# A change to a kernel

A Trainium2 kernel in raw Bass. Each change is traced through the code before it is run; then its result is given, and at the end why.

## The inputs

The reference program's inputs, by name, type and shape:

~~~text
L0_attn_x: float32 [2, 1024, 128]
L0_attn_wq: float32 [1024, 128]
L0_attn_wk: float32 [1024, 128]
L0_attn_wv: float32 [1024, 128]
L0_attn_wo: float32 [128, 1024]
L0_ffn_router_w: float32 [128, 8]
L0_ffn_router_b: float32 [8]
L0_ffn_w1: float32 [8, 128, 256]
L0_ffn_b1: float32 [8, 256]
L0_ffn_w2: float32 [8, 256, 128]
L0_ffn_b2: float32 [8, 128]
L1_attn_qkv: float32 [384, 128]
L1_attn_wo: float32 [128, 128]
L1_ffn_fast_b: float32 [16, 16]
L1_ffn_w_fc: float32 [512, 128]
L1_ffn_w_proj: float32 [128, 512]
L1_ffn_u: float32 [512, 16]
L1_ffn_v: float32 [16, 128]
L1_ffn_gate: float32 []
~~~

## The kernel

This version passes the check below. Parts that the changes do not touch are left out, as marked.

~~~python
# ... lines 1 to 3 stand in the diff
from concourse import mybir
F32 = mybir.dt.float32
BF16 = mybir.dt.bfloat16
U32 = mybir.dt.uint32
ALU = mybir.AluOpType
ACT = mybir.ActivationFunctionType
AX = mybir.AxisListType
P = 128
B, S, D = 2, 1024, 128
T = B * S
NT = T // P
ST = S // P
BANK = 512
TPB = BANK // P
NB = T // BANK
HEADS = 16
# ... lines 20 to 22 left out
DH1 = D // HEADS
HPG = 4
G1 = HEADS // HPG
E, TOPK, F0 = 8, 2, 256
CAP = -(-T * TOPK * 5 // (E * 4))
FC0 = F0 // P
UNITS = FC0 * NB
F1 = 512
FC1 = F1 // P
# ... lines 32 to 40 stand in the diff
PARTS = 3
STACK = PARTS * PARTS * DH1
KIB = 1024
REGION = 160
C_IDENT, C_CAUSAL, C_UPPER, C_IOTA, C_END = 0, 128, 256, 384, 392
# ... lines 46 to 53 left out
def rotary_table():
    inv = (1.0 / np.float32(10000.0) ** (np.arange(0, DH1, 2, dtype=np.float32) / np.float32(DH1))).astype(np.float32)
    angle = np.arange(S, dtype=np.float32)[None, :] * inv[:, None]
# ... lines 57 to 68 stand in the diff
        self.rounds = []
        self.at_step = [[] for _ in range(self.n + 8)]
# ... lines 71 to 78 left out
        for step in range(self.n + 8):
            if 2 <= step < self.n + 2:
                c, b, qt, h = self.items[step - 2]
# ... lines 82 to 84 left out
            if project:
                c, at = divmod(step, self.per)
                for c2, b2, start in ((c, 1, 1), (c + 1, 0, self.per // B + 1)):
# ... lines 88 to 93 stand in the diff
    def add(self, step, what, args, engines):
        for e in engines:
# ... lines 96 to 101 stand in the diff
        return 0 <= i < self.n and self.items[i][3] == self.heads - 1
    def split_number(self, c, b, what, j):
        return ((c * B + b) - 1) * 4 + what * 2 + j
    def projected(self, c, b, what, j, engine):
        return next(n for w, args, n in self.rounds if w == "P" and args == (c, b, what, j))[engine]
    def projection(self, c, b, what, j):
        return next(r for r, (w, args, _) in enumerate(self.rounds) if w == "P" and args == (c, b, what, j))
# ... lines 109 to 119 left out
def build(nc, x, w0, wo0, router_w, router_b, w1, b1, w2, b2, wl1, wo1, fast_bT, w_fc, w_proj, uT, v, gate,
          consts, rotary, out):
    with ExitStack() as ctx:
        def sb(name, shape, dt=F32):
            return ctx.enter_context(nc.sbuf_tensor(name, shape, dt))
        def sem(name):
            return ctx.enter_context(nc.semaphore(name))
        region_at = -(-nc.sbuf_base // 64) * 64
        sb("region", [P, (REGION * KIB + region_at - nc.sbuf_base) // 4 + 8])
        def at(kib, name, shape, dt=F32):
            return nc.alloc_sbuf_tensor_at(name, shape, dt, offset=region_at + kib * KIB)
# ... lines 131 to 135 left out
        V0 = at(112, "V0", [P, B, ST, P])
        PT0 = at(120, "PT0", [P, 2, HPC, S])
# ... lines 138 to 144 stand in the diff
        lg, ex, top, before, wgt, sel0, sel1, keep = (router[:, n, :, :] for n in range(8))
        idx = at(52, "idx", [P, NT, 8], U32)
        selb = at(53, "selb", [P, NT, E], BF16)
        beforeb = at(54, "beforeb", [P, NT, E], BF16)
# ... lines 149 to 161 stand in the diff
        xn = at(148, "xn", [P, NT, D])
        relu = at(0, "relu", [P, FC1, T])
        X = sb("X", [P, NT, D])
        xnT = sb("xnT", [P, T])
# ... lines 166 to 176 left out
        ident = cst[:, C_IDENT:C_IDENT + P]
# ... lines 178 to 182 left out
        nmax = sb("nmax", [P, 4])
        scratch = sb("scratch", [1, 3])
# ... lines 185 to 191 stand in the diff
        rbs = sb("rbs", [1, E])
# ... lines 193 to 199 stand in the diff
        uTs = sb("uTs", [RANK, F1])
        vs = sb("vs", [RANK, D])
# ... lines 202 to 210 left out
        split = nc.dram_tensor("split", (2, PARTS, D, T), BF16, kind="Internal").ap()
        factors = nc.dram_tensor("factors", (CH0 * B, HPC, S), F32, kind="Internal").ap()
        pS = [ctx.enter_context(nc.psum_tensor(f"pS{i}", [P, 2 * BANK], F32)) for i in range(2)]
        pT = [ctx.enter_context(nc.psum_tensor(f"pT{i}", [P, BANK], F32)) for i in range(TBANKS)]
        pO = ctx.enter_context(nc.psum_tensor("pO", [P, BANK], F32))
        bank = [pS[0][:, 0:BANK], pS[0][:, BANK:2 * BANK], pS[1][:, 0:BANK], pS[1][:, BANK:2 * BANK],
                pT[0][:, :], pT[1][:, :], pT[2][:, :], pO[:, :]]
        ld_x, ld_c = sem("ld_x"), sem("ld_c")
        ld_w0, ld_w = sem("ld_w0"), sem("ld_w")
        ld_rot = sem("ld_rot")
        ld_half = [sem("ld_half0"), sem("ld_half1")]
        ld_w1 = [sem("ld_w1_0"), sem("ld_w1_1")]
        ld_w2 = [sem("ld_w2_0"), sem("ld_w2_1")]
# ... lines 224 to 228 left out
        yn_ready = [sem(f"yn_ready{k}") for k in range(5)]
        x_added = [sem(f"x_added{k}") for k in range(5)]
        xn_ready = [sem(f"xn_ready{k}") for k in range(5)]
        tr_done = [sem(f"tr_done{k}") for k in range(5)]
        xnT_ready = [sem(f"xnT_ready{k}") for k in range(5)]
        y_done = [sem(f"y_done{k}") for k in range(5)]
        dens_inverted, turned, turned_copied, factors_out, factors_in, rescaled = (sem(n) for n in ("dens_inverted", "turned", "turned_copied", "factors_out", "factors_in", "rescaled"))
        split_step, wide_ready, ld_wo1 = sem("split_step"), sem("wide_ready"), sem("ld_wo1")
        names = ["s", "mx", "z", "p", "t", "cp_act", "cp_dve", "rd1", "rd", "o", "rs", "n"]
# ... lines 238 to 246 stand in the diff
        rank_done = sem("rank_done")
# ... lines 248 to 254 stand in the diff
        w1e_done, w2e_done, we_ready = sem("w1e_done"), sem("w2e_done"), sem("we_ready")
# ... lines 256 to 261 stand in the diff
            for j in range(NB):
                sp.dma_start(X[:, j * TPB:(j + 1) * TPB, :],
                             x[j * BANK:(j + 1) * BANK, :].rearrange("(n p) d -> p n d", p=P)).then_inc(ld_x, 16)
# ... lines 265 to 305 left out
            for c in range(CH0):
# ... lines 307 to 309 left out
                if c + 1 < CH0:
                    sp.wait_ge(A[0]["t"], plan.projection(c, 1, 2, 1) + 1)
                    sp.dma_start(w0s[:, :, :], w0[c + 1, :, :, :]).then_inc(ld_w0, 16)
                spread(2 * c)
                if c + 1 < CH0:
# ... lines 315 to 351 stand in the diff
                             X[:, j * TPB:(j + 1) * TPB, :]).then_inc(stored, 16)
            sp.wait_ge(stored, 16 * NB)
        @block.gpsimd
        def _(pool):
            def powers(k):
                for what, j in stage_order(k):
                    if what == "y moments":
                        power_of(k, 0, j)
                    if what == "y norm":
                        t = slice(j * TPB, (j + 1) * TPB)
                        pool.wait_ge(yn_ready[k], j + 1)
                        pool.tensor_tensor(X[:, t, :], X[:, t, :], yn[:, j % 2, :, :], ALU.add).then_inc(x_added[k], 1)
                    if what == "x moments":
                        power_of(k, 1, j)
            def power_of(k, w, j):
                r = rstd[:, w, j * TPB:(j + 1) * TPB]
                pool.wait_ge(var[w][k], j + 1)
                pool.tensor_tensor(r, r, power[:, :], ALU.pow).then_inc(rst[w][k], 1)
# ... lines 370 to 411 left out
            for half in range(CH0 * B):
# ... lines 413 to 417 left out
                values = attnT[:, half % B, half // B, :]
                pool.wait_ge(A[0]["n"], (half + 1) * ST)
# ... lines 420 to 430 stand in the diff
        def _(act):
            def copies_T(k):
                for j in range(NB):
                    act.wait_ge(tr_done[k], j + 1)
                    nc.scalar.copy(xnT[:, j * BANK:(j + 1) * BANK], bank[4 + j]).then_inc(xnT_ready[k], 1)
            def projected(a, args, p):
# ... lines 437 to 446 left out
                elif what == 1:
                    nc.scalar.copy(Kh[0:DH0, b, 0, cols], p[0:DH0, :])
                    i = nc.scalar.copy(Kh[DH0:P, b, 1, cols], p[DH0:P, :])
# ... lines 450 to 455 stand in the diff
            def attention(k):
                a, plan = A[k], L[k]
                PT = PT0 if k == 0 else PT1
                def rounds_out(i):
                    for r in plan.at_step[i]:
                        what, args, copies = plan.rounds[r]
                        if "act" not in copies:
                            continue
# ... lines 464 to 469 stand in the diff
                        if g >= 2:
                            act.wait_ge(a["o"], g - 1)
                        nc.scalar.copy(PT[:, g % 2, h, k0 * P:(k0 + nk) * P], pT[r % TBANKS][:, 0:nk * P])\
                            .then_inc(a["cp_act"], 1)
                def exponential(i):
                    if i < plan.n:
                        _, b, qt, h = plan.items[i]
# ... lines 477 to 490 left out
                        nc.scalar.activation(probs[:, i % NPROB, 0:n], src[:, 0:n], ACT.Exp,
                                             bias=nmax[:, i % 4:i % 4 + 1], scale=-1.0,
                                             accum_out=total).then_inc(a["p"], 1)
                for i in range(plan.n + QUEUED + 1):
# ... lines 495 to 497 left out
                        exponential(i)
                        rounds_out(i)
# ... lines 500 to 505 stand in the diff
                projected(A[0], L[0].rounds[r][1], pT[r % TBANKS][:, :])
            attention(0)
            act.wait_ge(lowA_done, 1)
            nc.scalar.activation(lowA[:, :], bank[4][0:RANK, 0:D], ACT.Copy, scale=gates[:, 0:1]).then_inc(lowA_ready, 1)
            act.wait_ge(w1e_done, 1)
            nc.scalar.copy(w1e[:, :], bank[5]).then_inc(we_ready, 1)
            act.wait_ge(w2e_done, 1)
            nc.scalar.copy(w2e[:, :, :], bank[6]).then_inc(we_ready, 1)
# ... lines 514 to 568 stand in the diff
                nc.scalar.copy(xnT[:, j * BANK:(j + 1) * BANK], bank[4 + j % 2]).then_inc(xnT_ready[3], 1)
                for f in range(FC1 + 1):
                    if f < FC1:
                        u = j * FC1 + f
                        act.wait_ge(fc_done, u + 1)
                        nc.scalar.activation(relu[:, f, j * BANK:(j + 1) * BANK], bank[6 + f % 2], ACT.Relu).then_inc(relu_ready, 1)
# ... lines 575 to 579 left out
        def _(dve):
            def moments(k, w, j, tile):
                for n in range(j * TPB, (j + 1) * TPB):
                    i = nc.vector.bn_stats(stats[:, w, n, :], tile(n))
                i.then_inc(st[w][k], 1)
                dve.wait_ge(st[w][k], 2 * j + 1)
                for n in range(j * TPB, (j + 1) * TPB):
                    i = nc.vector.bn_aggr(mv[:, w, n, :], stats[:, w, n, :])
                i.then_inc(st[w][k], 1)
                dve.wait_ge(st[w][k], 2 * j + 2)
                nc.vector.tensor_scalar_add(rstd[:, w, j * TPB:(j + 1) * TPB], mv[:, w, j * TPB:(j + 1) * TPB, 1], EPS)\
                    .then_inc(var[w][k], 1)
            def norm(k, w, j, tile, to, done):
                dve.wait_ge(rst[w][k], j + 1)
                for n in range(j * TPB, (j + 1) * TPB):
                    i = nc.vector.tensor_scalar(to(n), tile(n), mv[:, w, n, 0:1], rstd[:, w, n:n + 1],
                                                ALU.subtract, ALU.mult)
                i.then_inc(done, 1)
            def norm_stage(k, y, y_ready):
                for what, j in stage_order(k):
                    if what == "y moments":
                        y_ready(j)
                        moments(k, 0, j, y)
                    if what == "y norm":
                        if j >= 2:
                            dve.wait_ge(x_added[k], j - 1)
                        norm(k, 0, j, y, lambda n: yn[:, j % 2, n % TPB, :], yn_ready[k])
                    if what == "x moments":
                        if k > 0:
                            dve.wait_ge(x_added[k], j + 1)
                        else:
                            dve.wait_ge(ld_x, 16 * (j + 1))
                        moments(k, 1, j, lambda n: X[:, n, :])
                    if what == "x norm":
                        norm(k, 1, j, lambda n: X[:, n, :], lambda n: xn[:, n, :], xn_ready[k])
# ... lines 615 to 628 left out
            def copy_turned(half):
                dve.wait_ge(turned, half + 1)
# ... lines 631 to 636 stand in the diff
                def outputs(g):
# ... lines 638 to 683 left out
                for i in range(plan.n + QUEUED + 2):
# ... lines 685 to 694 left out
                    if i < plan.n:
# ... lines 696 to 701 stand in the diff
                            continue
# ... lines 703 to 728 left out
            nc.vector.tensor_scalar(half_down[:, :], wsc[:, :], -0.5, None, ALU.mult).then_inc(q_d, 1)
# ... lines 730 to 732 left out
                return lambda j: dve.wait_ge(y_done[k], j + 1)
# ... lines 734 to 741 stand in the diff
            dve.wait_ge(r_, 1)
            nc.vector.tensor_tensor(lg, logits,
                                    m1[:, :].rearrange("p (n o) -> p n o", o=1).to_broadcast([P, NT, E]),
                                    ALU.subtract).then_inc(r_, 1)
# ... lines 746 to 781 left out
            nc.vector.tensor_tensor(wgt, wgt, keep, ALU.mult).then_inc(wgt_ready, 1)
            dve.wait_ge(wgt_ready, 1)
            for j in range(NB):
# ... lines 785 to 830 stand in the diff
            norm_stage(4, y_tile, y_ready(4))
        @block.tensor
        def _(pe):
# ... lines 834 to 840 left out
            def project(args, p):
                _, b, what, j = args
# ... lines 843 to 845 left out
                for t in range(TPB):
# ... lines 847 to 852 stand in the diff
                if half >= 1:
                    pe.wait_ge(turned_copied, half)
# ... lines 855 to 881 left out
            def attention(k):
                a, plan = A[k], L[k]
                def scores(i):
# ... lines 885 to 888 left out
                    if k == 0 and i % (plan.per // B) == 0:
                        if i == 0:
                            for e2 in ("act", "dve"):
                                pe.wait_ge(a["cp_" + e2], plan.projected(c, b, 1, 1, e2))
# ... lines 893 to 900 stand in the diff
                        if c0 >= c1:
                            continue
                        last = c1 == qt + 1
                        if k == 0:
# ... lines 905 to 914 stand in the diff
                    else:
                        nc.tensor.matmul(pS[i % 2][:, (off + qt) * P:(off + qt + 1) * P], identb[:, :], causalb[:, :],
                                         start=False, stop=True).then_inc(a["s"], 1)
                for i in range(plan.n + QUEUED + 1):
# ... lines 919 to 925 left out
                    if i < plan.n + 2:
                        if i >= 2:
                            pe.wait_ge(a["p"], i - 1)
                        for r in plan.at_step[i]:
                            what, args, copies = plan.rounds[r]
# ... lines 931 to 933 left out
                            if what == "P":
# ... lines 935 to 940 stand in the diff
                                    m = nc.tensor.transpose(pT[r % TBANKS][:, kt * P:(kt + 1) * P],
# ... lines 942 to 981 left out
            pe.wait_ge(xnT_ready[1], NB)
            for n in range(NT):
                nc.tensor.matmul(bank[4][:, n * E:(n + 1) * E], xnT[:, n * P:(n + 1) * P], rws[:, :],
# ... lines 985 to 1012 stand in the diff
            pe.wait_ge(wgt_ready, 1)
# ... lines 1014 to 1017 left out
            for n in range(NT):
                if n % TPB == 0:
                    pe.wait_ge(wgT_ready, n // TPB + 1)
                m = nc.tensor.matmul(bank[4 + n // TPB][:, (n % TPB) * P:(n % TPB + 1) * P], wgT[:, n * P:(n + 1) * P],
# ... lines 1022 to 1059 stand in the diff
            pe.wait_ge(ld_wo1, 16)
            for n in range(NT):
# ... lines 1062 to 1113 left out
    args = [nc.dram_tensor(f"in_{n}", a.shape, mybir.dt.from_np(a.dtype), kind="ExternalInput").ap() for n, a in arrays.items()]
# ... lines 1115 to 1118 left out
~~~

## The check

Each version is built for the chip and then run in the instruction-level simulator with its race detector on. The run must end, and the outputs must be finite and agree with the reference within bounds. A version can fail by a data race, a semaphore race, a deadlock, NaN or inf, wrong values, a read of memory that it has not written, or a refusal by the build. The simulator fills memory that was never written with NaN and refuses most reads of bytes that still belong to an earlier tile. The race detector takes semaphore waits and drains, with what follows from them, as order. Queue order serves between TensorE's matmuls and transposes, except in the row-tile case below; on another engine it does not order a compute instruction's write after an earlier compute instruction's read, whatever the distance. It also counts as data races, when nothing orders them, two engines on one PSUM bank and 32-partition quadrant, reads included; two matmuls from different row tiles of one tiling mode into one bank and quadrant; and two Pool instructions in which different Q7 cores both read or both write the same 16 partitions, the cores being counted from each operand's start partition. A wait on an engine's compute instruction covers its earlier compute instructions. Most reads of SBUF or PSUM bytes last written under another tensor's name are refused, padding included.

## Change 1, to the kernel above

~~~diff
--- before.py
+++ after.py
@@ -1,3 +1,4 @@
+import collections
 from contextlib import ExitStack
 import numpy as np
 import concourse.bass as bass
@@ -32,9 +33,9 @@
 RANK = 16
 NPROB = 3
 TBANKS = 3
-PROJ1 = (0, 1, 2, 3, 6, 7)
+PROJ1 = (6, 7, 2, 3)
 QUEUED = 4
-NMASK = 4
+NMASK = 3
 EPS = 1e-5
 MASKED = -1e30
 F32R = mybir.dt.float32r
@@ -57,12 +58,23 @@
     cos, sin = np.cos(angle), np.sin(angle)
     cos8, sin8 = np.concatenate([cos, cos]), np.concatenate([-sin, sin])
     return np.ascontiguousarray(np.stack([np.tile(cos8, (HEADS, 1)), np.tile(sin8, (HEADS, 1))], 1), np.float32)
+NORM_STEPS = {1: ("ym", 2), 2: ("ym", 3), 4: ("yn", 2), 5: ("yn", 3), 7: ("xm", 2), 8: ("xm", 3), 10: ("xn", 2), 11: ("xn", 3)}
+ROTATE_STEPS = {38: ("cos", 2), 39: ("cos", 3), 41: ("add", 2), 42: ("add", 3), 44: ("left", 2, 0), 47: ("left", 2, 1),
+                53: ("left", 3, 0), 57: ("left", 3, 1)}
+PART_STEPS = {43: (2, 0), 46: (2, 1), 51: (3, 0), 55: (3, 1)}
+SECOND_BATCH = collections.defaultdict(list)
+for _j in (2, 3):
+    SECOND_BATCH[11 + _j].append(("N", _j))
+    for _what in range(5):
+        SECOND_BATCH[16 + 2 * ((_j - 2) * 5 + _what)].append(("Q", (_j, _what)))
 class Attention:
     def __init__(self, heads, turns, copies, project):
         self.heads = heads
         tiles = list(range(ST)) if heads > 2 else [t + h * (ST // 2) for t in range(ST // 2) for h in range(2)]
         order = [(0, qt) for qt in tiles] + [(1, qt) for qt in reversed(tiles)]
         self.order = [(c, b, qt) for c in range(turns) for b, qt in order]
+        if heads > 2:
+            self.order = [(c, b, qt) for b in range(B) for c in range(turns) for qt in (tiles if c % 2 == 0 else reversed(tiles))]
         self.items = [(c, b, qt, h) for c, b, qt in self.order for h in range(heads)]
         self.n = len(self.items)
         self.per = self.n // turns
@@ -88,6 +100,9 @@
                     u, odd = divmod(at - start, 2)
                     if 0 <= u < 6 and not odd and c2 < turns:
                         self.project(step, c2, b2, u)
+            if not project:
+                for r, args in SECOND_BATCH[step]:
+                    self.add(step, r, args, ["act"])
             self.done_by.append(dict(self.copied))
     def project(self, step, c, b, u):
         self.add(step, "P", (c, b, u // 2, u % 2), ["act", "dve"] if (c, b) == (0, 0) and u // 2 < 2 else ["act"])
@@ -96,6 +111,10 @@
             self.copied[e] += 1
         self.at_step[step].append(len(self.rounds))
         self.rounds.append((what, args, {e: self.copied[e] for e in engines}))
+    def side(self, what, args):
+        return next(r for r, (w, a, _) in enumerate(self.rounds) if (w, a) == (what, args))
+    def side_copied(self, what, args):
+        return self.rounds[self.side(what, args)][2]["act"]
     def group(self, i):
         return i // self.heads
     def ends_group(self, i):
@@ -138,7 +157,7 @@
         raw = at(156, "raw", [P, 2, BANK])
         probs = at(136, "probs", [P, NPROB, S])
         yn = at(136, "yn", [P, 2, TPB, D])
-        hT = at(0, "hT", [P, 2, FC0, T])
+        hT = at(0, "hT", [P, 2, FC0, S])
         acc = at(32, "acc", [P, NT, D])
         wgT = at(40, "wgT", [E, T])
         router = at(48, "router", [P, 8, NT, E])
@@ -149,13 +168,17 @@
         attn1T = at(0, "attn1T", [P, B, G1, S])
         V1 = at(32, "V1", [P, NT, P])
         Zb = at(40, "Zb", [P, NMASK, S], BF16)
-        Sm = at(48, "Sm", [P, NMASK, S])
-        cs = at(56, "cs", [P, 2, S])
+        Sm = at(46, "Sm", [P, NMASK, S])
+        parts1 = at(58, "parts1", [P, PARTS, S], BF16)
         QS = at(64, "QS", [P, B, HPG, S], BF16)
         KS = at(80, "KS", [P, B, HPG, S], BF16)
-        rot = at(96, "rot", [P, 8, S])
+        rot = [at(96, "rot0", [P, 4, S]), at(16, "rot1", [P, 4, S])]
         PT1 = at(96, "PT1", [P, 2, HPG, S])
-        parts = at(136, "parts", [P, 2, PARTS, S], BF16)
+        parts0 = at(136, "parts0", [P, 2, PARTS, S], BF16)
+        yn2 = at(132, "yn2", [P, 2, TPB, D])
+        cos = at(148, "cos", [P, S])
+        sin = at(156, "sin", [P, S])
+        xn2 = at(152, "xn2", [P, ST, D])
         rdb = at(128, "rdb", [P, 2, P])
         rs = at(129, "rs", [P, 2, P])
         wo1s = at(130, "wo1s", [P, G1, D])
@@ -185,7 +208,6 @@
         m1 = sb("m1", [P, NT])
         idxf = sb("idxf", [P, NT, TOPK])
         gsum = sb("gsum", [P, NT])
-        wcol = sb("wcol", [P, 2, NT])
         w0s = sb("w0s", [P, 3, P])
         wo0s = sb("wo0s", [P, CH0, D])
         rws = sb("rws", [P, E])
@@ -193,7 +215,6 @@
         w1s = sb("w1s", [P, 2, F0])
         w2s = sb("w2s", [P, 2, FC0, D])
         b1s = sb("b1s", [P, E, FC0])
-        b1e = sb("b1e", [P, 2, FC0])
         b2s = sb("b2s", [E, D])
         wl1s = sb("wl1s", [P, 5, P])
         fbs = sb("fbs", [RANK, RANK])
@@ -238,9 +259,8 @@
         A = [{n: sem(f"a{k}_{n}") for n in names} for k in range(2)]
         proj1, proj1_copied = sem("proj1"), sem("proj1_copied")
         pO_cleared = sem("pO_cleared")
-        rope, rope_sin, part_a, part_v, part_stored = sem("rope"), sem("rope_sin"), sem("part_a"), sem("part_v"), [sem("part_stored0"), sem("part_stored1")]
+        rope_cos, rope_sin, rope_done, part_a, part_v, part_stored = sem("rope_cos"), sem("rope_sin"), sem("rope_done"), sem("part_a"), sem("part_v"), sem("part_stored")
         ld_stack = [sem("ld_stack0"), sem("ld_stack1")]
-        b1_ready = sem("b1_ready")
         lg_done = sem("lg_done")
         r_ = sem("router_step")
         ex_ready = sem("ex_ready")
@@ -248,7 +268,6 @@
         wgt_ready = sem("wgt_ready")
         wgT_done, wgT_ready = sem("wgT_done"), sem("wgT_ready")
         b2_done = sem("b2_done")
-        wcol_ready = sem("wcol_ready")
         up_done, h_ready, down_done, added = sem("up_done"), sem("h_ready"), sem("down_done"), sem("added")
         q_d, q_p = sem("scales_ready"), sem("quant_step")
         lowA_done, lowA_ready = sem("lowA_done"), sem("lowA_ready")
@@ -256,6 +275,15 @@
         fc_done, relu_ready, sq_ready = sem("fc_done"), sem("relu_ready"), sem("sq_ready")
         stored = sem("stored")
         L = [Attention(HPC, CH0, ["act", "dve"], True), Attention(HPG, G1, ["act"], False)]
+        per_batch = FC0 * S // BANK
+        def split_step_of(i, j):
+            return 2 * j + i + 1 if i < 2 else 2 * i + j + 1
+        def down_bank(m, j):
+            return 4 + j + (2 * (m % 2) if m < E else 0)
+        def part_of(i):
+            return parts0[:, i, :, :] if i < 2 else parts1[:, :, :]
+        def rotated(i, swapped):
+            return rot[i // 2][:, 2 * (i % 2) + swapped, :]
         block = ctx.enter_context(nc.Block())
         @block.sync
         def _(sp):
@@ -315,37 +343,46 @@
                     halves(c + 1, 0)
             spread(B * CH0 - 1)
             sp.wait_ge(y_done[1], NB)
-            sp.dma_start(cs[:, :, :], rotary).then_inc(ld_rot, 16)
             sp.dma_start(wo1s[:, :, :], wo1).then_inc(ld_wo1, 16)
-            with sp.Fori(0, E // 2 - 1) as t:
-                for e in range(2):
-                    sp.wait_ge(up_done, (t * 2 + e) * UNITS + UNITS)
-                    sp.dma_start(w1s[:, e, :], w1[bass.ds(t * 2 + 2 + e, 1), :, :].rearrange("o p f -> p (o f)")).then_inc(ld_w1[e], 16)
-                    sp.wait_ge(down_done, (t * 2 + e) * NB + NB)
-                    sp.dma_start(w2s[:, e, :, :], w2[bass.ds(t * 2 + 2 + e, 1), :, :].rearrange("o (c p) d -> p (o c) d", p=P)).then_inc(ld_w2[e], 16)
-            def stacks(b, g):
+            sp.wait_ge(tr_done[1], NB)
+            sp.dma_start(cos[:, :], rotary[:, 0, :]).then_inc(ld_rot, 16)
+            sp.dma_start(sin[:, :], rotary[:, 1, :]).then_inc(ld_rot, 16)
+            for m in range(2, B * E):
+                e = m % E
+                sp.wait_ge(up_done, (m - 1) * per_batch)
+                sp.dma_start(w1s[:, m % 2, :], w1[e, :, :]).then_inc(ld_w1[m % 2], 16)
+                sp.wait_ge(down_done, (m - 1) * (S // BANK))
+                sp.dma_start(w2s[:, m % 2, :, :], w2[e, :, :].rearrange("(c p) d -> p c d", p=P)).then_inc(ld_w2[m % 2], 16)
+            def stacks(half):
+                b, g = divmod(half, G1)
                 def heads(w, parts):
                     return split[w, parts, g * (HPG * DH1):(g + 1) * (HPG * DH1), b * S:(b + 1) * S]\
                         .rearrange("k (h d) s -> k d h s", h=HPG)
                 for i in range(PARTS):
                     for j in range(PARTS):
                         row = (i * PARTS + j) * DH1
-                        sp.dma_start(QS[row:row + DH1, b, :, :], heads(0, slice(i, i + 1)).rearrange("k d h s -> (k d) h s"))\
-                            .then_inc(ld_stack[b], 16)
-                        sp.dma_start(KS[row:row + DH1, b, :, :], heads(1, slice(j, j + 1)).rearrange("k d h s -> (k d) h s"))\
-                            .then_inc(ld_stack[b], 16)
-            for i in range(2):
-                sp.wait_ge(part_a, 2 * i + 2)
-                sp.wait_ge(part_v, 2 * i + 2)
-                sp.dma_start(split[i, :, :, 0:S].rearrange("k p s -> p k s"), parts[:, i, :, :]).then_inc(part_stored[i], 16)
-            for b in range(B):
-                for i in range(2):
-                    sp.wait_ge(part_stored[i], 16 * (b + 1))
-                stacks(b, 0)
-            for g in range(G1 - 1):
-                for b in range(B):
-                    sp.wait_ge(A[1]["s"], g * L[1].per + (b + 1) * L[1].per // B)
-                    stacks(b, g + 1)
+                        sp.dma_start(QS[row:row + DH1, half % 2, :, :], heads(0, slice(i, i + 1)).rearrange("k d h s -> (k d) h s"))\
+                            .then_inc(ld_stack[half % 2], 16)
+                        sp.dma_start(KS[row:row + DH1, half % 2, :, :], heads(1, slice(j, j + 1)).rearrange("k d h s -> (k d) h s"))\
+                            .then_inc(ld_stack[half % 2], 16)
+            def store(i):
+                sp.wait_ge(part_a, split_step_of(i, 1))
+                sp.wait_ge(part_v, split_step_of(i, 1))
+                b = i // 2
+                sp.dma_start(split[i % 2, :, :, b * S:(b + 1) * S].rearrange("k p s -> p k s"), part_of(i)).then_inc(part_stored, 16)
+            store(0)
+            store(1)
+            sp.wait_ge(part_stored, 32)
+            stacks(0)
+            stacks(1)
+            for half in range(2, G1 * B):
+                sp.wait_ge(A[1]["s"], (half - 1) * (L[1].per // B))
+                if half == G1:
+                    sp.wait_ge(part_stored, 64)
+                stacks(half)
+                if half == 2:
+                    store(2)
+                    store(3)
             for j in range(NB):
                 sp.wait_ge(x_added[4], j + 1)
                 sp.dma_start(out[j * BANK:(j + 1) * BANK, :].rearrange("(n p) d -> p n d", p=P),
@@ -420,11 +457,23 @@
                 pool.wait_ge(factors_in, 16 * HPC * (half + 1))
                 pool.tensor_tensor(values, values, rsb0, ALU.mult).then_inc(rescaled, 1)
             powers(1)
-            powers(2)
-            pool.wait_ge(ld_rot, 16)
-            for i in range(4):
-                pool.wait_ge(proj1_copied, 5 * (i // 2 * 2 + 1) + i % 2 * 2 + 2)
-                pool.tensor_tensor(rot[:, 2 * i + 1, :], rot[:, 2 * i + 1, :], cs[:, 1, :], ALU.mult).then_inc(rope_sin, 1)
+            for b in range(B):
+                banks = range(b * NB // B, (b + 1) * NB // B)
+                for j in banks:
+                    power_of(2, 0, j)
+                for j in banks:
+                    pool.wait_ge(yn_ready[2], j + 1)
+                    t = slice(j * TPB, (j + 1) * TPB)
+                    pool.tensor_tensor(X[:, t, :], X[:, t, :], yn2[:, j % 2, :, :], ALU.add).then_inc(x_added[2], 1)
+                for j in banks:
+                    power_of(2, 1, j)
+                pool.wait_ge(ld_rot, 32)
+                for i in (2 * b, 2 * b + 1):
+                    if b == 0:
+                        pool.wait_ge(proj1_copied, 5 + 2 * i + 2)
+                    else:
+                        pool.wait_ge(A[1]["cp_act"], L[1].side_copied("Q", (3, 2 * (i - 2) + 1)))
+                    pool.tensor_tensor(rotated(i, 1), rotated(i, 1), sin[:, :], ALU.mult).then_inc(rope_sin, 1)
             powers(3)
             powers(4)
         @block.scalar
@@ -450,6 +499,18 @@
                 else:
                     i = nc.scalar.copy(V0[:, b, j * TPB:(j + 1) * TPB, :], p)
                 i.then_inc(a["cp_act"], 1)
+            def projected1(j, what, p):
+                if what == 4:
+                    return nc.scalar.copy(V1[:, j * TPB:(j + 1) * TPB, :], p)
+                return nc.scalar.copy(rotated(j // 2 * 2 + what // 2, what % 2)[:, j % 2 * BANK:(j % 2 + 1) * BANK], p)
+            def part(i, j):
+                if i == 3 and j == 0:
+                    act.wait_ge(part_stored, 48)
+                if j == 0:
+                    act.wait_ge(rope_done, i + 1)
+                else:
+                    act.wait_ge(part_v, split_step_of(i, 0))
+                nc.scalar.copy(part_of(i)[:, j, :], rotated(i, 0)).then_inc(part_a, 1)
             def factors_out(a, g):
                 act.wait_ge(a["o"], g + 1)
                 nc.scalar.copy(rs[:, g % 2, :], pO[:, P:2 * P]).then_inc(a["rs"], 1)
@@ -464,6 +525,12 @@
                         act.wait_ge(a["t"], r + 1)
                         if what == "P":
                             projected(a, args, pT[r % TBANKS][:, :])
+                            continue
+                        if what == "N":
+                            nc.scalar.copy(xnT[:, args * BANK:(args + 1) * BANK], pT[r % TBANKS][:, :]).then_inc(a["cp_act"], 1)
+                            continue
+                        if what == "Q":
+                            projected1(*args, pT[r % TBANKS][:, :]).then_inc(a["cp_act"], 1)
                             continue
                         item, k0, nk = args
                         h, g = plan.items[item][3], plan.group(item)
@@ -500,6 +567,8 @@
                     else:
                         rounds_out(i)
                         exponential(i)
+                        if i in PART_STEPS:
+                            part(*PART_STEPS[i])
             copies_T(0)
             for r in range(L[0].ahead):
                 act.wait_ge(A[0]["t"], r + 1)
@@ -514,55 +583,32 @@
             copies_T(1)
             act.wait_ge(r_, 2)
             nc.scalar.activation(ex[:, :, :], lg[:, :, :], ACT.Exp).then_inc(ex_ready, 1)
-            def gelus(e, buf):
-                act.wait_ge(b1_ready, e + 1)
-                for u in range(UNITS):
+            def gelus(m):
+                for u in range(per_batch):
                     f, j = u % FC0, u // FC0
-                    act.wait_ge(up_done, e * UNITS + u + 1)
-                    nc.scalar.activation(hT[:, buf, f, j * BANK:(j + 1) * BANK], bank[u % 4], ACT.Gelu,
-                                         bias=b1e[:, buf, f:f + 1]).then_inc(h_ready, 1)
-            gelus(0, 0)
+                    act.wait_ge(up_done, m * per_batch + u + 1)
+                    nc.scalar.activation(hT[:, m % 2, f, j * BANK:(j + 1) * BANK], bank[u % 4 if m < E else u % 2], ACT.Gelu,
+                                         bias=b1s[:, m % E, f:f + 1]).then_inc(h_ready, 1)
+            act.wait_ge(ld_w, 16 * 12)
+            gelus(0)
             for j in range(NB):
                 act.wait_ge(wgT_done, j + 1)
                 nc.scalar.copy(wgT[:, j * BANK:(j + 1) * BANK], bank[4 + j][0:E, :]).then_inc(wgT_ready, 1)
-            with act.Fori(0, E // 2 - 1) as t:
-                gelus(t * 2 + 1, 1)
-                gelus(t * 2 + 2, 0)
-            gelus(E - 1, 1)
-            def part(i, j):
-                if j == 0 and i >= 2:
-                    act.wait_ge(part_stored[i % 2], 16)
-                if j == 0:
-                    act.wait_ge(rope, 2 * i + 2)
-                else:
-                    act.wait_ge(part_v, 2 * i + 1)
-                nc.scalar.copy(parts[:, i % 2, j, :], rot[:, 2 * i, :]).then_inc(part_a, 1)
-            for j in range(-1, NB):
-                if j < NB - 1:
-                    act.wait_ge(tr_done[2], j + 2)
-                    nc.scalar.copy(xnT[:, (j + 1) * BANK:(j + 2) * BANK], bank[4 + (j + 1) % 2]).then_inc(xnT_ready[2], 1)
-                if j < 0:
-                    continue
-                for what in range(5):
-                    u = j * 5 + what
-                    p = bank[PROJ1[u % len(PROJ1)]]
-                    act.wait_ge(proj1, u + 1)
-                    if what < 4:
-                        to = rot[:, (j // 2) * 4 + what, (j % 2) * BANK:(j % 2 + 1) * BANK]
-                    else:
-                        to = V1[:, j * TPB:(j + 1) * TPB, :]
-                    nc.scalar.copy(to, p).then_inc(proj1_copied, 1)
-                    if u in (10, 12, 14, 16):
-                        part((u - 10) // 4, (u - 10) // 2 % 2)
-            for i in range(2, 4):
-                part(i, 0)
-                part(i, 1)
-                act.wait_ge(part_v, 2 * i + 2)
-                act.wait_ge(part_a, 2 * i + 2)
-                act.dma_start(split[i % 2, :, :, S:2 * S].rearrange("k p s -> p k s"), parts[:, i % 2, :, :])\
-                    .then_inc(part_stored[i % 2], 16)
-            act.wait_ge(part_stored[0], 32)
-            act.wait_ge(part_stored[1], 32)
+            for m in range(1, B * E):
+                gelus(m)
+                if m == E + 3:
+                    for j in range(2):
+                        act.wait_ge(tr_done[2], j + 1)
+                        nc.scalar.copy(xnT[:, j * BANK:(j + 1) * BANK], bank[2 + j]).then_inc(xnT_ready[2], 1)
+                if m in (E + 3, E + 4):
+                    j = m - E - 3
+                    for what in range(5):
+                        u = j * 5 + what
+                        act.wait_ge(proj1, u + 1)
+                        projected1(j, what, bank[PROJ1[u % len(PROJ1)]]).then_inc(proj1_copied, 1)
+                if m in (E + 5, E + 6):
+                    part(0, m - E - 5)
+                    part(1, m - E - 5)
             attention(1)
             for j in range(NB):
                 act.wait_ge(tr_done[3], j + 1)
@@ -631,6 +677,38 @@
                 if half >= 1:
                     dve.wait_ge(factors_out, 16 * half)
                 nc.vector.tensor_copy(factorsT[:, :], pO[0:HPC * ST, P:2 * P]).then_inc(turned_copied, 1)
+            def second_norm(what, j):
+                def tile(n):
+                    return acc[:, n, :] if what[0] == "y" else X[:, n, :]
+                if what == "ym":
+                    moments(2, 0, j, tile)
+                elif what == "yn":
+                    if j >= 2:
+                        dve.wait_ge(x_added[2], j - 1)
+                    norm(2, 0, j, tile, lambda n: yn2[:, j % 2, n % TPB, :], yn_ready[2])
+                elif what == "xm":
+                    dve.wait_ge(x_added[2], j + 1)
+                    moments(2, 1, j, tile)
+                else:
+                    if j >= 2:
+                        dve.wait_ge(tr_done[2], 2)
+                    norm(2, 1, j, tile, lambda n: xn2[:, n % ST, :], xn_ready[2])
+            def rotate(what, i):
+                if what == "cos":
+                    dve.wait_ge(ld_rot, 32)
+                    if i < 2:
+                        dve.wait_ge(proj1_copied, 5 + 2 * i + 1)
+                    else:
+                        dve.wait_ge(A[1]["cp_act"], L[1].side_copied("Q", (3, 2 * (i - 2))))
+                    nc.vector.tensor_tensor(rotated(i, 0), rotated(i, 0), cos[:, :], ALU.mult).then_inc(rope_cos, 1)
+                else:
+                    dve.wait_ge(rope_cos, i + 1)
+                    dve.wait_ge(rope_sin, i + 1)
+                    nc.vector.tensor_tensor(rotated(i, 0), rotated(i, 0), rotated(i, 1), ALU.add).then_inc(rope_done, 1)
+            def left(i, j):
+                to = rotated(i, 0) if j == 0 else part_of(i)[:, 2, :]
+                dve.wait_ge(part_a, split_step_of(i, j))
+                nc.vector.tensor_tensor(to, rotated(i, 0), part_of(i)[:, j, :], ALU.subtract).then_inc(part_v, 1)
             def attention(k, put):
                 a, plan = A[k], L[k]
                 PT = PT0 if k == 0 else PT1
@@ -696,6 +774,14 @@
                         maximum(i)
                     if summed:
                         spread(plan.group(i - 2))
+                    if k == 1 and i in NORM_STEPS:
+                        second_norm(*NORM_STEPS[i])
+                    if k == 1 and i in ROTATE_STEPS:
+                        what, *rest = ROTATE_STEPS[i]
+                        if what == "left":
+                            left(*rest)
+                        else:
+                            rotate(what, *rest)
                     for r in plan.at_step[i]:
                         what, args, copies = plan.rounds[r]
                         if "dve" not in copies:
@@ -734,8 +820,6 @@
             dve.wait_ge(ld_half[0], CH0 * (16 * 6))
             dve.wait_ge(ld_half[1], CH0 * (16 * 6))
             norm_stage(1, y_tile, y_ready(1))
-            nc.vector.tensor_copy(b1e[:, 0, :], b1s[:, 0, :]).then_inc(b1_ready, 1)
-            nc.vector.tensor_copy(b1e[:, 1, :], b1s[:, 1, :]).then_inc(b1_ready, 1)
             dve.wait_ge(lg_done, 1)
             logits = bank[4][:, 0:NT * E].rearrange("p (n e) -> p n e", n=NT)
             nc.vector.tensor_reduce(m1[:, :], logits, AX.X, ALU.max).then_inc(r_, 1)
@@ -785,46 +869,35 @@
                 dve.wait_ge(b2_done, j + 1)
                 nc.vector.tensor_copy(acc[:, j * TPB:(j + 1) * TPB, :], bank[4 + j].rearrange("p (n d) -> p n d", n=TPB))\
                     .then_inc(added, TPB)
-            def weighted_sums(t, more):
-                dve.wait_ge(added, t * (2 * NT) + NT)
-                nc.vector.memset(scratch[:, 0:1], 0.0)
-                for e in range(2):
-                    nc.vector.tensor_copy(wcol[:, e, :], wgt[:, :, bass.ds(t * 2 + e, 1)].rearrange("p n o -> p (n o)"))\
-                        .then_inc(wcol_ready, 1)
-                for e in range(2):
-                    if more:
-                        dve.wait_ge(h_ready, (t * 2 + e) * UNITS + UNITS)
-                        nc.vector.memset(scratch[:, 1 + e:2 + e], 0.0)
-                        nc.vector.tensor_copy(b1e[:, e, :], b1s[:, bass.ds(t * 2 + 2 + e, 1), :].rearrange("p o f -> p (o f)"))\
-                            .then_inc(b1_ready, 1)
-                    dve.wait_ge(wcol_ready, t * 2 + 2)
-                    for n in range(NT):
-                        if n % TPB == 0:
-                            dve.wait_ge(down_done, (t * 2 + e) * NB + n // TPB + 1)
-                        nc.vector.scalar_tensor_tensor(acc[:, n, :], bank[4 + n // TPB][:, (n % TPB) * P:(n % TPB + 1) * P],
-                                                       wcol[:, e, n:n + 1], acc[:, n, :], ALU.mult, ALU.add).then_inc(added, 1)
-            with dve.Fori(0, E // 2 - 1) as t:
-                weighted_sums(t, True)
-            weighted_sums(E // 2 - 1, False)
-            norm_stage(2, lambda n: acc[:, n, :], lambda j: dve.wait_ge(added, E * NT + (j + 1) * TPB))
-            dve.wait_ge(ld_rot, 16)
-            def left(i, j):
-                to = rot[:, 2 * i, :] if j == 0 else parts[:, i % 2, 2, :]
-                dve.wait_ge(part_a, 2 * i + j + 1)
-                nc.vector.tensor_tensor(to, rot[:, 2 * i, :], parts[:, i % 2, j, :], ALU.subtract).then_inc(part_v, 1)
-            for i in range(5):
-                if i < 4:
-                    dve.wait_ge(proj1_copied, 5 * (i // 2 * 2 + 1) + i % 2 * 2 + 1)
-                    nc.vector.tensor_tensor(rot[:, 2 * i, :], rot[:, 2 * i, :], cs[:, 0, :], ALU.mult).then_inc(rope, 1)
-                if i >= 1:
-                    left(i - 1, 0)
-                if i < 4:
-                    dve.wait_ge(rope, 2 * i + 1)
-                    dve.wait_ge(rope_sin, i + 1)
-                    nc.vector.tensor_tensor(rot[:, 2 * i, :], rot[:, 2 * i, :], rot[:, 2 * i + 1, :], ALU.add).then_inc(rope, 1)
-                if i >= 1:
-                    left(i - 1, 1)
-            dve.wait_ge(proj1_copied, 20)
+            def sums(m, banks):
+                for j in banks:
+                    dve.wait_ge(down_done, m * 2 + j + 1)
+                    for t in range(TPB):
+                        n = m // E * ST + j * TPB + t
+                        nc.vector.scalar_tensor_tensor(acc[:, n, :], bank[down_bank(m, j)][:, t * P:(t + 1) * P],
+                                                       wgt[:, n, m % E:m % E + 1], acc[:, n, :], ALU.mult, ALU.add).then_inc(added, 1)
+            for m in range(E):
+                sums(m, (0, 1))
+            for what in ("ym", "yn", "xm", "xn"):
+                second_norm(what, 0)
+                second_norm(what, 1)
+                if what != "xn":
+                    sums(E + "ym yn xm xn".split().index(what) // 2, ("ym yn xm xn".split().index(what) % 2,))
+            sums(E + 1, (1,))
+            sums(E + 2, (0, 1))
+            sums(E + 3, (0, 1))
+            rotate("cos", 0)
+            rotate("cos", 1)
+            sums(E + 4, (0, 1))
+            rotate("add", 0)
+            rotate("add", 1)
+            left(0, 0)
+            left(1, 0)
+            sums(E + 5, (0, 1))
+            left(0, 1)
+            left(1, 1)
+            sums(E + 6, (0, 1))
+            sums(E + 7, (0, 1))
             nc.vector.memset(pO[:, 0:P], 0.0).then_inc(pO_cleared, 1)
             attention(1, lambda g, b, qt: attn1T[:, b, g, qt * P:(qt + 1) * P])
             norm_stage(3, y_tile, y_ready(3))
@@ -847,6 +920,18 @@
                     col = b * S + j * BANK + t * P
                     m = nc.tensor.matmul(p[:, t * P:(t + 1) * P], xnT[:, col:col + P], w0s[:, 2, :],
                                          start=True, stop=True)
+                return m
+            def transpose1(j, p):
+                pe.wait_ge(xn_ready[2], j + 1)
+                for t in range(TPB):
+                    m = nc.tensor.transpose(p[:, t * P:(t + 1) * P], xn2[:, (j * TPB + t) % ST, :], ident)
+                return m
+            def project1(j, which, p):
+                if which < 4:
+                    return nc.tensor.matmul(p, wl1s[:, which, :], xnT[:, j * BANK:(j + 1) * BANK], start=True, stop=True)
+                for t in range(TPB):
+                    m = nc.tensor.matmul(p[:, t * P:(t + 1) * P], xnT[:, (j * TPB + t) * P:(j * TPB + t + 1) * P],
+                                         wl1s[:, 4, :], start=True, stop=True)
                 return m
             def turn(half):
                 pe.wait_ge(dens_inverted, half + 1)
@@ -893,8 +978,9 @@
                         else:
                             pe.wait_ge(split_step, 2 * HPC * (plan.split_number(c, b, 1, 1) + 1))
                         pe.wait_ge(ld_half[b], (c + 1) * (16 * 6))
+                    half = i // (plan.per // B)
                     if k == 1 and i % (plan.per // B) == 0:
-                        pe.wait_ge(ld_stack[b], (c + 1) * (16 * 2 * PARTS * PARTS))
+                        pe.wait_ge(ld_stack[half % 2], (half // 2 + 1) * (16 * 2 * PARTS * PARTS))
                     off = shift(k, qt) // P
                     split_at = TPB - off
                     for c0, c1 in ((0, min(qt + 1, split_at)), (split_at, qt + 1)):
@@ -905,10 +991,10 @@
                             c1 = max(c1, 2)
                             lhs, rhs = Qs[:, b, h, q], (Kh, Kl)
                         else:
-                            lhs, rhs = QS[0:STACK, b, h, q], (KS[0:STACK],)
+                            lhs, rhs = QS[0:STACK, half % 2, h, q], (KS[0:STACK],)
                         for n, keys in enumerate(rhs):
                             m = nc.tensor.matmul(pS[i % 2][:, (off + c0) * P:(off + c1) * P], lhs,
-                                                 keys[:, b, h, c0 * P:c1 * P], start=(n == 0),
+                                                 keys[:, b if k == 0 else half % 2, h, c0 * P:c1 * P], start=(n == 0),
                                                  stop=(n == len(rhs) - 1 and (k == 0 or not last)))
                     if k == 0:
                         m.then_inc(a["s"], 1)
@@ -935,6 +1021,12 @@
                                 if args[1:] == (0, 0, 0):
                                     pe.wait_ge(ld_w0, args[0] * 16 + 16)
                                 m = project(args, pT[r % TBANKS][:, :])
+                            elif what == "N":
+                                m = transpose1(args, pT[r % TBANKS][:, :])
+                            elif what == "Q":
+                                j, which = args
+                                pe.wait_ge(a["cp_act"], plan.side_copied("N", j))
+                                m = project1(j, which, pT[r % TBANKS][:, :])
                             else:
                                 item, k0, nk = args
                                 for kt in range(nk):
@@ -985,28 +1077,28 @@
                                  start=(n == 0), stop=False, skip_group_check=True)
             nc.tensor.matmul(bank[4][:, 0:NT * E], onesf[:, :], rbs[:, :].rearrange("o (n e) -> o n e", n=1).to_broadcast([1, NT, E]),
                              start=False, stop=True, skip_group_check=True).then_inc(lg_done, 1)
-            def up(e, buf, first=False):
-                pe.wait_ge(ld_w1[buf], (e - buf) * 8 + 16)
-                for u in range(UNITS):
-                    f, j = u % FC0, u // FC0
-                    if not first or u >= 4:
-                        pe.wait_ge(h_ready, e * UNITS + u - 3)
-                    nc.tensor.matmul(bank[u % 4], w1s[:, buf, f * P:(f + 1) * P], xnT[:, j * BANK:(j + 1) * BANK],
-                                     start=True, stop=True).then_inc(up_done, 1)
-            def down(e, buf):
-                pe.wait_ge(ld_w2[buf], (e - buf) * 8 + 16)
-                for n in range(NT):
-                    if n % TPB == 0:
-                        j = n // TPB
-                        pe.wait_ge(h_ready, e * UNITS + FC0 * (j + 1))
-                        pe.wait_ge(added, e * NT + (j + 1) * TPB)
-                    for f in range(FC0):
-                        m = nc.tensor.matmul(bank[4 + n // TPB][:, (n % TPB) * P:(n % TPB + 1) * P],
-                                             hT[:, buf, f, n * P:(n + 1) * P], w2s[:, buf, f, :],
-                                             start=(f == 0), stop=(f == FC0 - 1))
-                    if n % TPB == TPB - 1:
-                        m.then_inc(down_done, 1)
-            up(0, 0, first=True)
+            def up(m):
+                pe.wait_ge(ld_w1[m % 2], 16 * (m // 2 + 1))
+                for u in range(per_batch):
+                    f, j = u % FC0, m // E * 2 + u // FC0
+                    if m >= 1:
+                        pe.wait_ge(h_ready, m * per_batch + u - 1 if m > E or u >= 2 and m == E else m * per_batch + u - 3)
+                    nc.tensor.matmul(bank[u % 4 if m < E else u % 2], w1s[:, m % 2, f * P:(f + 1) * P],
+                                     xnT[:, j * BANK:(j + 1) * BANK], start=True, stop=True).then_inc(up_done, 1)
+            def down(m):
+                pe.wait_ge(ld_w2[m % 2], 16 * (m // 2 + 1))
+                for j in range(2):
+                    last = m - 2 if m <= E else m - 1
+                    pe.wait_ge(h_ready, m * per_batch + FC0 * (j + 1))
+                    pe.wait_ge(added, NT + (last * ST + (j + 1) * TPB if last >= 0 else 0))
+                    for t in range(TPB):
+                        for f in range(FC0):
+                            n = j * TPB + t
+                            i = nc.tensor.matmul(bank[down_bank(m, j)][:, t * P:(t + 1) * P],
+                                                 hT[:, m % 2, f, n * P:(n + 1) * P], w2s[:, m % 2, f, :],
+                                                 start=(f == 0), stop=(f == FC0 - 1))
+                    i.then_inc(down_done, 1)
+            up(0)
             pe.wait_ge(r_, 8 + NT)
             nc.tensor.matmul(bank[5][:, 0:NT * E], upperb[:, :], selb[:, :, :], start=True, stop=False)
             nc.tensor.matmul(bank[5][:, 0:NT * E], onesb[:, :], beforeb[:, :, :], start=False, stop=True).then_inc(rank_done, 1)
@@ -1022,38 +1114,24 @@
                                      b2s[:, :], start=True, stop=True)
                 if n % TPB == TPB - 1:
                     m.then_inc(b2_done, 1)
-            with pe.Fori(0, E // 2 - 1) as t:
-                for e in range(2):
-                    up(t * 2 + e + 1, 1 - e)
-                    down(t * 2 + e, e)
-            up(E - 1, 1)
-            down(E - 2, 0)
-            down(E - 1, 1)
-            pe.wait_ge(added, (E + 1) * NT)
-            for j in range(-1, NB):
-                if j < NB - 1:
-                    pe.wait_ge(xn_ready[2], j + 2)
-                    if j >= 1:
-                        pe.wait_ge(xnT_ready[2], j)
-                    for t in range(TPB):
-                        m = nc.tensor.transpose(bank[4 + (j + 1) % 2][:, t * P:(t + 1) * P], xn[:, (j + 1) * TPB + t, :], ident)
-                    m.then_inc(tr_done[2], 1)
-                if j < 0:
-                    continue
-                pe.wait_ge(xnT_ready[2], j + 1)
-                for what in range(5):
-                    u = j * 5 + what
-                    if u >= len(PROJ1):
-                        pe.wait_ge(proj1_copied, u - len(PROJ1) + 1)
-                    p = bank[PROJ1[u % len(PROJ1)]]
-                    if what < 4:
-                        m = nc.tensor.matmul(p, wl1s[:, what, :], xnT[:, j * BANK:(j + 1) * BANK], start=True, stop=True)
-                    else:
-                        for t in range(TPB):
-                            m = nc.tensor.matmul(p[:, t * P:(t + 1) * P], xnT[:, (j * TPB + t) * P:(j * TPB + t + 1) * P],
-                                                 wl1s[:, 4, :], start=True, stop=True)
-                    m.then_inc(proj1, 1)
-            pe.wait_ge(proj1_copied, 20)
+            for m in range(B * E):
+                if m + 1 < B * E:
+                    up(m + 1)
+                if m == E + 2:
+                    pe.wait_ge(h_ready, E * per_batch)
+                    for j in range(2):
+                        transpose1(j, bank[2 + j]).then_inc(tr_done[2], 1)
+                down(m)
+                if m in (E + 2, E + 3):
+                    j = m - E - 2
+                    pe.wait_ge(xnT_ready[2], 2)
+                    pe.wait_ge(added, NT + E * ST)
+                    for which in range(5):
+                        u = j * 5 + which
+                        if u >= len(PROJ1):
+                            pe.wait_ge(proj1_copied, u - len(PROJ1) + 1)
+                        project1(j, which, bank[PROJ1[u % len(PROJ1)]]).then_inc(proj1, 1)
+            pe.wait_ge(proj1_copied, 10)
             pe.wait_ge(pO_cleared, 1)
             attention(1)
             pe.wait_ge(A[1]["n"], len(L[1].order))
~~~

### Trace

1. Hunks in order.
- Constants: `PROJ1 = (6, 7, 2, 3)`, `NMASK = 3`, the step tables, `SECOND_BATCH`; `order` becomes batch-outermost.
- `Attention`: adds "N" and "Q" rounds; `side` and `side_copied`.
- Tiles: `hT` holds one batch; `Sm`, `parts0`, `parts1`, `rot` (two tensors), `yn2`, `cos`, `sin`, `xn2`; `wcol` and `b1e` go.
- Semaphores: `rope` splits into `rope_cos` and `rope_done`; one `part_stored`; `b1_ready` and `wcol_ready` go.
- sync: unrolled weight loads, `stacks(half)`, `store(i)`.
- Pool: stage 2 by batch. Scalar: `gelus(m)`, `part`, `projected1`. Vector: `second_norm`, `rotate`, `left`, `sums`. Tensor: `up(m)`, `down(m)`, `transpose1`, `project1`, the half index in `scores`.

2. Space, in KiB. `hT` 2·2·1024·4 = 16, 0–16. `rot1` 16–32. `acc` and `V1` 32–40. `Zb` 6, 40–46. `Sm` 12, 46–58. `parts1` 6, 58–64. `QS` 64–80, `KS` 80–96. `rot0` 96–112 under `PT1` 96–128. `yn2` 132–136, `parts0` and `probs` 136–148, `cos` 148–152, `xn2` 152–156, `sin` 156–160. The region ends at 160 and fits. Overlaps are in time only.

3. Is `acc` lost to `V1`? Batch 0 `V1` is 32–36, the bytes of `acc[0..7]`. Its copies wait `proj1`, which follows `xnT_ready[2]`, the transposes and `xn_ready[2]`, all after the "yn" reads. Batch 1 `V1` comes in rounds at step 24 or later, behind `xn_ready[2]` from steps 10 and 11. No loss.

4. `cos` lies over the old `xn`. sync runs `sp.wait_ge(tr_done[1], NB)` first, so the PE reads are finished. `probs` over `parts0`: scores wait `ld_stack`, loaded after `sp.wait_ge(part_stored, 32)`. `rot1` 16–32 over `attn1T` batch 1: batch 1 outputs follow its scores, which follow `store(2)` and `store(3)`. Settled by those waits.

5. `up` banks, `per_batch` = 4. m=1, u=0: waits `h_ready` 1, bank 0 freed by unit 0. m=8, u=0: waits 29, unit 28 used bank 0. m=8, u=2: bank 0 again, waits 33, unit 32. m=15, u=3: waits 62, unit 61 used bank 1. Counts agree. `transpose1` into banks 2 and 3 waits `h_ready` 32, after the last gelu there.

6. Projections: u=0..3 use banks 6, 7, 2, 3. Banks 6 and 7 last hold `down(7)`; `added` NT+64 = 80 is reached at the end of `sums(7)`. Banks 2 and 3 are freed by `xnT_ready[2]` 2. u=4 waits `proj1_copied` 1; u=9 waits 6. Scalar copies j=0 after `gelus(11)` and j=1 after `gelus(12)`; both `up` calls are issued before the projections that need them. No cycle.

7. Rotation counts. i=0: cos waits 6, sin 7; i=1: 8 and 9, maximum 10. `split_step_of` gives 1, 3 / 2, 4 / 5, 6 / 7, 8, matching the issue orders of `part` and `left`. `part(3, 0)` waits `part_stored` 48; `store(2)` needs only step 6 and s ≥ 32 from `stacks(2)`. The steps 43–57 are reachable, so no deadlock there.

8. Stacks: `per // B` = 32. Half 2 overwrites slot 0 at s ≥ 32, half 7 overwrites slot 1 at s ≥ 192. `ld_stack` asks 288·(half//2+1). Consistent.

9. `hT` slot m%2: `gelus(m)` waits `up_done` of m, and PE issues `up(m)` after `down(m-2)`, so that read is covered. Weight loads wait `up_done` (m-1)·4 and `down_done` (m-1)·2, which cover m-2.

10. `down` against `acc`. The bank condition is `last = m - 2 if m <= E else m - 1`. For m=1, last = -1, so PE waits only `added` ≥ 16. Banks 6 and 7 are new, so for PSUM this is enough.

11. What does that leave for Vector? `sums(1, ...)` begins with `dve.wait_ge(down_done, 3)`, then `scalar_tensor_tensor(acc[:, 0, :], ..., acc[:, 0, :], ...)`. `sums(0)` read and wrote `acc[:, 0, :]` eight instructions earlier. Is anything ordering the two? `down_done` 3 comes from `down(1)`, which waited `added` ≥ 16, the count from the initial copies, before any `sums(0)` increment. `up(2)` before it waits `h_ready` only, and Scalar's gelus wait `up_done` only. No path comes from `sums(0)`.

12. The old text had the path: `pe.wait_ge(added, e * NT + (j + 1) * TPB)` in `down(e)` covered the previous expert's sums of the same tiles. A middle trip now, m=4, j=0: PE waits 16+16+4 = 36, the end of `sums(2)` j=0; `sums(3)` j=0 ends at 44. Last such trip, m=7: waits 60 where 68 would cover `sums(6)`. For m ≥ 9, last = m-1 and the path is back; m=8 starts batch 1 tiles untouched since the copies.

13. Does Vector queue order serve? The Trainium skill's Vector page says the per-op drain is a start gap and not a data-visibility fence, though one intervening op removed the stale read measured. Seven ops lie between here, so the values may well be right. The check, however, states that off TensorE queue order never orders a write after an earlier read, whatever the distance. `sums(0)` reads `acc[:, 0, :]` and `sums(1)` writes it with no wait.

14. A related place: `second_norm("ym", 0)` calls `moments` on `acc[:, 0..3, :]` straight after `sums(7)`. The removed `norm_stage(2, ...)` call waited `added`; nothing here does. It is a read after write eight instructions back, a weaker case by distance. At steps 1 and 2 of the attention, the batch 1 reads have waited instructions between.

15. Operands: `wgt[:, n, m % E:m % E + 1]` and `b1s[:, m % E, f:f + 1]` are [P, 1] fp32 in SBUF, legal for their engines. `act.wait_ge(ld_w, 16 * 12)` depends on loads in omitted lines.

16. Weighing: PSUM reuse, the rotation counts and the stacks hold. The gap in steps 11 and 12 is in the code on every schedule, and is met first at `sums(1)`; step 14 comes later. Forecast: the detector reports a data race on `acc` between consecutive experts on Vector. The doubt is whether it takes the read-after-write distance of eight instructions as order for the in-place update.

Verdict before the run: it fails with a data race (chance of passing: 30 in 100).

### Result

The version failed with a data race.

~~~text
RaceCondition: Single-core race (core 0)
READ(acc_60) without proper synchronization with prior op WRITE(acc_60) which is DVE instruction #1106, but this READ is only synchronized with DVE instructions through #1105.
Prior Instruction I-7115 : DVE TensorScalarPtr wait:S[down_done]>=1 out=[dt.float32@acc_60_set:[[2048, 128], [1, 128]]] in=[dt.float32@pT0_set:[[512, 128], [1, 128]], dt.float32@router_62_set+512:[[1024, 128], [1, 1]], dt.float32@acc_60_set:[[2048, 128], [1, 128]]] op0=AluOpType.mult reverse0=False op1=AluOpType.add reverse1=False apply_transpose=False is_tensor_scalar_addr=False is_scalar_tensor_tensor=True is_tensor_tensor_scan=False negate_second_output=False  update:S[added]++1
Current Instruction I-7125 : DVE TensorScalarPtr wait:S[down_done]>=3 out=[dt.float32@acc_60_set:[[2048, 128], [1, 128]]] in=[dt.float32@pT2_set:[[512, 128], [1, 128]], dt.float32@router_62_set+513:[[1024, 128], [1, 1]], dt.float32@acc_60_set:[[2048, 128], [1, 128]]] op0=AluOpType.mult reverse0=False op1=AluOpType.add reverse1=False apply_transpose=False is_tensor_scalar_addr=False is_scalar_tensor_tensor=True is_tensor_tensor_scan=False negate_second_output=False  update:S[added]++1
~~~

## Trying a fix

Step 11: I-7115 (`down_done` 1) is `sums(0)` on `acc[:, 0, :]`, #1106; I-7125 (`down_done` 3), in `sums(1)`, is ordered only through #1105. `sums` must wait `added` for the previous expert's same bank. Step 14's read in "ym" needs the same wait.

~~~diff
--- before.py
+++ after.py
@@ -682,4 +682,5 @@
                     return acc[:, n, :] if what[0] == "y" else X[:, n, :]
                 if what == "ym":
+                    dve.wait_ge(added, NT + (j // 2 * E + E - 1) * ST + (j % 2 + 1) * TPB)
                     moments(2, 0, j, tile)
                 elif what == "yn":
@@ -873,4 +874,6 @@
                 for j in banks:
                     dve.wait_ge(down_done, m * 2 + j + 1)
+                    if m >= 1:
+                        dve.wait_ge(added, NT + (m - 1) * ST + (j + 1) * TPB)
                     for t in range(TPB):
                         n = m // E * ST + j * TPB + t
~~~

`sums(1)` now waits 20 and 24, the ends of both banks of `sums(0)`. The "ym" waits are 76, 80, 140 and 144, the last sums of each bank. All these increments come earlier in Vector's order, so no wait can deadlock, and no space changes. The remaining risk is a second fault that the first hid, in the left-out attention lines, with `NMASK` 3 and the side rounds, or in the reused region. Chance of passing: 73 in 100.

The patched version passed the check.

The pass confirms that the two added waits order what the detector checks; it does not test the "ym" wait alone. The patched version was not run on a chip. The patch cures the fault and keeps PE's run-ahead. Some of its waits are surplus. At m = 8 `sums` asks 76 and 80 where NT covers those tiles. From m = 9 the wait in `down` already gives the order. The "ym" wait for j = 1 follows a wait on `st` inside `moments` that already covers `sums(7)`. All of these wait on Vector's own earlier updates, and leave PE's waits as the change made them.

## Why change 1 failed

The rule is the check's: on Vector, only waits and drains count as order. Before the change, `pe.wait_ge(added, e * NT + (j + 1) * TPB)` made expert 1 wait 20, which covers expert 0's first four tiles, and `down_done` carried that order back to Vector. On a chip likely only the checker objects (not run): the Trainium skill's Vector page measured stale same-engine reads, and one intervening op removed them. Seven stand here, but its cases are not this one.

The trace in hindsight. The forecast was right, by the right cause: steps 11 and 12 decided it, and 36, 44, 60 and 68 recount.

Step 10, "Banks 6 and 7 are new": false. The b2 matmuls fill `bank[4 + n // TPB]`, banks 4 to 7; waiting `added` 16 covers their copies.

Step 11, "waits `h_ready` only": false. `up(2)` also waits `ld_w1[0]` ≥ 32, but sync's loads wait only PE counts, so no path appears.

Step 14, "a weaker case by distance": false. Both distances are eight. By the code it was a second fault of the same kind (not run alone); the patched version waits `added` 76 there for j = 0.

Step 13 paired a read with a later write; the message pairs a write with a later read. The result settles step 16's doubt.

To carry over. When a wait on another engine is relaxed to let it run ahead, check whether it was also the only order between dependent accesses on the engine that posts the count, such as successive in-place updates, and recount that order for the first, middle and last trips. When a read moves and its own wait is dropped, as in "ym", look for what orders it now.
